# A change to a kernel

A Trainium2 kernel in raw Bass. Each change is traced through the code before it is run; then its result is given, and at the end why.

## The inputs

From the reference program:

~~~python
kernel_name = 'mk_prb_d1_jaxref_r8_3d8673'
~~~

The reference program's inputs, by name, type and shape:

~~~text
L0_attn_x: float32 [2, 1024, 256]
L0_attn_qkv_w: float32 [16, 48]
L0_attn_conv_w0: float32 [8, 1, 3, 3]
L0_attn_conv_b0: float32 [8]
L0_attn_conv_w1: float32 [8, 1, 3, 3]
L0_attn_conv_b1: float32 [8]
L0_attn_proj_w: float32 [16, 16]
L0_attn_proj_b: float32 [16]
L0_attn_ln_w: float32 [16]
L0_attn_ln_b: float32 [16]
L0_ffn_gate_weight: float32 [16, 256]
L0_ffn_e_score_correction_bias: float32 [16]
L0_ffn_gate_proj: float32 [16, 176, 256]
L0_ffn_up_proj: float32 [16, 176, 256]
L0_ffn_down_proj: float32 [16, 256, 176]
L0_ffn_shared_gate_w: float32 [352, 256]
L0_ffn_shared_up_w: float32 [352, 256]
L0_ffn_shared_down_w: float32 [256, 352]
~~~

## The kernel

This version passes the check below. Parts that the changes do not touch are left out, as marked.

~~~python
from contextlib import ExitStack
import concourse.bass as bass
from concourse import mybir
F32 = mybir.dt.float32
F32R = mybir.dt.float32r
I32 = mybir.dt.int32
ALU = mybir.AluOpType
ACT = mybir.ActivationFunctionType
AX = mybir.AxisListType
P = 128
B = 2
ROWS = 1024
H = 256
KT = H // P
T = B * ROWS
C = 16
TOK = H // C
WIN = 8
HD = C // 2
NE = 16
TOP = 6
I = 176
HALF = I // 2
SI = 2 * I
NBLK = 4
BT = T // NBLK
TILES = BT // P
SHARED = -(-SI // P)
UNITS = SHARED * NBLK
UP = 2 * KT * P
WTILE = UP + H
LN_EPS = 1e-5
COMBO = 3 * HD * P
NT = T * TOP // P + NE - 1
RT = NT + 1
KEEP = 8
REC = KT * 2 * I + 2 * H
XW = H + NE
RING = 7
LEAD = 4
LANES = 6
FLIGHT_AHEAD, FLIGHT = 2, 3
# ... lines 43 to 49 stand in the diff
DONE = {first: min(mark * TOP + NE - 1, NT) for first, mark in zip((0,) + MARKS[1:], MARKS[1:])}
C_QKV, C_PROJ, C_GATE = 0, 3 * C, 4 * C
C_ROW = C_GATE + KT * NE
R_BIAS, R_LNW, R_LNB, R_PB, R_CW, R_CB = 0, NE, NE + C, NE + 2 * C, NE + 3 * C, NE + 3 * C + 6 * HD
CONSTS = C_ROW + R_CB + 1
WARM_UP = 16
VISITS = C // 2
ROWS_AT = 6
QKV_JOBS = B * WIN * 2
EARLY_JOBS = QKV_JOBS // 2
# ... lines 60 to 86 stand in the diff
    return next((m for m in range(n - 1, -1, -1) if place_of(m) == place_of(n)), None)
# ... lines 88 to 94 stand in the diff
    if s not in range(5):
        return (), (), ()
    n = FIRST_JOBS + (0, 2, 4, 7, 10)[s]
    return ((n,), (), (n + 1,)) if s < 2 else ((n,), (n + 1,), (n + 2,))
def on_vector(n):
    return n >= EARLY_JOBS and n % 4 == 3
def job(n):
    if n < EARLY_JOBS:
        return 0, n // 2, n % 2
    return 1, n % WIN, (n - EARLY_JOBS) // WIN
class Tally:
    def __init__(self):
        self.n = 0
    def add(self, k=1):
        self.n += k
    def value(self):
        return self.n
def build(nc, x, wall, wexp, consts, out):
    ctx = ExitStack()
    with ctx:
        cursor = [16512]
        def at(name, shape, dt=F32, offset=None):
            size = 4
            for n in shape[1:]:
                size *= n
            if offset is None:
                offset = cursor[0]
                cursor[0] += -(-size // 32) * 32
            return nc.alloc_sbuf_tensor_at(name, shape, dt, offset=offset)
        def sem(name):
# ... lines 125 to 131 stand in the diff
        sc = at("sc", [P, HD * P])
        cst = at("cst", [P, CONSTS])
        ident = at("ident", [P, P])
        mask8 = at("mask8", [P, WIN])
        stats = at("stats", [P, TOK, 6])
        mv = at("mv", [P, TOK, 2])
        rstd = at("rstd", [P, TOK])
        expo = at("expo", [P, 8])
        idle = at("idle", [P, 1])
        gw = at("gw", [P, KT, 2 * NE], F32R)
        lane_f = at("lane_f", [P, 1])
# ... lines 143 to 150 stand in the diff
        raw_at = cursor[0]
        raw = at("raw", [P, SHARED, WTILE])
        w_lo = at("w_lo", [P, SHARED, WTILE], F32R, raw_at)
        w_hi = at("w_hi", [P, SHARED, WTILE], F32R)
        in_hi = at("in_hi", [P, 2, BT], F32R)
        zrow = at("zrow", [P, XW])
        assert cursor[0] <= after_q, cursor[0] - after_q
        cursor[0] = after_q
        xrow = at("xrow", [P, C * XW])
        t_at = cursor[0]
        xT_hi = at("xT_hi", [P, KT, T], F32R)
        xT_lo = at("xT_lo", [P, KT, T], F32R)
        after_t, cursor[0] = cursor[0], t_at
        xg = at("xg", [P, RING, XW])
        assert cursor[0] <= t_at + T * 4
        cursor[0] = t_at + T * 4
        y_s = at("y_s", [P, YRING, H])
        pblk = at("pblk", [P, P])
        prow = at("prow", [2, P], F32R)
        ones = at("ones", [2, P], F32R)
        mx = at("mx", [P, 2, P])
        assert cursor[0] <= t_at + 2 * T * 4
        cursor[0] = t_at + 2 * T * 4
        xgT = at("xgT", [P, 2, KT * P])
# ... lines 175 to 181 stand in the diff
        wrec = at("wrec", [P, NE * REC])
        after_w, cursor[0] = cursor[0], wrec_at + TAIL * REC * 4
        sil_at = cursor[0]
        sil = at("sil", [P, 2, BT])
        in_lo = at("in_lo", [P, 2, BT], F32R, sil_at)
        tri = at("tri", [P, P], F32R)
        all1 = at("all1", [P, P], F32R)
        selm = at("selm", [P, (TOK + len(MARKS)) * NE], F32R)
        ediag = at("ediag", [P, P], F32R)
        whole = at("whole", [P, (len(MARKS) + 1) * NE], I32)
        assert cursor[0] <= after_w, cursor[0] - after_w
        cursor[0] = after_w
        assert cursor[0] <= 229344, cursor[0]
        guA = [ctx.enter_context(nc.psum_tensor(f"gate{i}", [P, BT], F32)) for i in range(2)]
        guB = [ctx.enter_context(nc.psum_tensor(f"up{i}", [P, BT], F32)) for i in range(2)]
        ps_y = ctx.enter_context(nc.psum_tensor("ps_y", [P, TILES * H], F32))
# ... lines 198 to 204 stand in the diff
        xg_in = [sem(f"xg_in{i}") for i in range(RING)]
        put = [sem(f"put{i}") for i in range(YRING)]
        got = [sem(f"got{i}") for i in range(PLACES)]
        added = sem("added")
        masks, zeros, gen, stat = sem("masks"), sem("zeros"), sem("gen"), sem("stat")
        rstd_ok, shift_ok, xn_ok = sem("rstd_ok"), sem("shift_ok"), sem("xn_ok")
        proj_ok, gw_ok, blk_ok, tp, hi_ok, lo_ok = sem("proj_ok"), sem("gw_ok"), sem("blk_ok"), sem("tp"), sem("hi_ok"), sem("lo_ok")
        logit_ps, sig_in, sig_ok = sem("logit_ps"), sem("sig_in"), sem("sig_ok")
        qkv_ps, qkv_ok, qkv_odd = sem("qkv_ps"), sem("qkv_ok"), sem("qkv_odd")
        tables, tri_ok, sel_ok, prefix_ps, ediag_ok, erow_ps, rows_ok = (
            sem("tables"), sem("tri_ok"), sem("sel_ok"), sem("prefix_ps"), sem("ediag_ok"), sem("erow_ps"), sem("rows_ok"))
        slots_ok, weights_ok, norm_ok = sem("slots_ok"), sem("weights_ok"), sem("norm_ok")
        wsplit_hi, wsplit_lo = sem("wsplit_hi"), sem("wsplit_lo")
        g_ps, u_ps, sil_ok, m_ok, ihi_ok, ilo_ok, ilo_dve = (
            sem("g_ps"), sem("u_ps"), sem("sil_ok"), sem("m_ok"), sem("ihi_ok"), sem("ilo_ok"), sem("ilo_dve"))
        d_ok, y_ok = sem("d_ok"), sem("y_ok")
        xt_ps, xt_sb, gu_ps, gate_ok, mid_ok, it_ps, it_sb, yt_ps, y_sb = (
            sem("xt_ps"), sem("xt_sb"), sem("gu_ps"), sem("gate_ok"), sem("mid_ok"), sem("it_ps"), sem("it_sb"),
            sem("yt_ps"), sem("y_sb"))
        step, sub_ok, exp_ok, att_ok, attx_ok = sem("step"), sem("sub_ok"), sem("exp_ok"), sem("att_ok"), sem("attx_ok")
        at_ps, at_sb, z_ps, z_sb, sq_ok = sem("at_ps"), sem("at_sb"), sem("z_ps"), sem("z_sb"), sem("sq_ok")
        var_ok, dev_ok = sem("var_ok"), sem("dev_ok")
        row = cst[:, C_ROW:CONSTS]
        begins = sc[:, 0:5 * (PARTS + 1) * NE].rearrange("p (n e) -> p n e", n=5)
        seg = sc[:, HD * P - TOK * NE:]
        xw = xrow[:, :].rearrange("p (c w) -> p c w", w=XW)
        attT = qkv[:, 0:4096].rearrange("p (m h r) -> p m h r", h=2, m=16)
        Z = qkv[:, 4096:8192]
        xn2 = qkv[:, 8192:12288]
        SC, VAL, PAIR, GS, GR, BEAT, EIGHT, SUM, ONE, TWO = 0, 256, 512, 896, 960, 1024, 1280, 1408, 1536, 1792
        MORE, SAME, COUNT = 512, 768, 1024
        prodf = prod[:, :, :].rearrange("p a b -> p (a b)")
        def area(a, n):
            return prodf[:, a:a + n]
        def ce(a):
            return area(a, 256).rearrange("p (c e) -> p c e", e=NE)
        def lane_runs():
# ... lines 242 to 248 stand in the diff
            if FIRST_JOBS <= n < EARLY_JOBS:
                return misc[1][:, :]
            if n < FIRST_JOBS:
                return (misc[1][:, :], ps_y[:, 0:2 * H], ps_y[:, 2 * H:4 * H])[n]
            return (misc[1][:, :], misc[0][:, :], ps_y[:, 0:2 * H], ps_y[:, 2 * H:4 * H])[n % 4]
        def qkv_home(bt, i, jh, br):
            c0 = (bt * 2 + br) * COMBO
            home = qkv[:, c0:c0 + COMBO].rearrange("p (t d k) -> p t d k", t=3, d=HD)
            if br == 0:
                return home[:, :, :, i * 16 + jh * 8:i * 16 + jh * 8 + 8]
            return home.rearrange("p t d (j i) -> p i t d j", i=WIN)[:, i, :, :, jh * 8:jh * 8 + 8]
        def landed(engine, lanes, n):
            for i, lane in enumerate(lanes):
                if len(range(i, n, LANES)):
                    engine.wait_ge(lane, 16 * len(range(i, n, LANES)))
# ... lines 264 to 274 stand in the diff
                if b == b_of:
                    engine.dma_start(yacc[run, c0 * H:c1 * H].rearrange("p (c w) -> p c w", w=H),
                                     x[b].rearrange("(c r) w -> r c w", c=C)[r, c0:c1, :]).then_inc(x_in[n], 16)
        def store_out(engine, i, b, done):
            c0, c1 = OUT_CHUNKS[i]
            engine.wait_ge(norm_ok, (c1 - 1) // TILES + 1)
            engine.wait_ge(added, TOP * sum(first < c1 for first, _ in GROUPS))
            for run, b_of, r in lane_runs():
                if b_of == b:
                    engine.dma_start(out[b].rearrange("(c r) w -> r c w", c=C)[r, c0:c1, :],
                                     yacc[run, c0 * H:c1 * H].rearrange("p (c w) -> p c w", w=H)).then_inc(done, 16)
        block = ctx.enter_context(nc.Block())
        @block.sync
        def _(sp):
            for n in range(len(XCHUNKS)):
                load_x(sp, n, 0)
                if n == 0:
                    sp.dma_start(raw[:, 0, :], wall[0]).then_inc(raw_in[0], 16)
                if n == 1:
                    sp.dma_start(cst[:, :], consts).then_inc(cst_in, 16)
            for m in (1, 2):
# ... lines 296 to 311 stand in the diff
            sp.wait_ge(weights_ok, 1)
            sp.wait_ge(m_ok, UNITS)
            sp.dma_start(wrec[:, TAIL * REC:], wexp[:, TAIL * REC:]).then_inc(tail_in, 16)
            sp.wait_ge(qkv_ps, QKV_JOBS - WIN)
            def load_tile(t):
                if t in READY:
                    landed(sp, sent, READY[t])
                if t >= RING:
                    sp.wait_ge(mid_ok, t - RING + 1)
                sp.dma_start(xg[:, t % RING, :], xs_dram[t * P:(t + 1) * P, :]).then_inc(xg_in[t % RING], 16)
            def store_tile(t):
                sp.wait_ge(y_sb, t + 1)
                sp.dma_start(y_dram[t * P:(t + 1) * P, :], y_s[:, t % YRING, :]).then_inc(put[t % YRING], 16)
            for t in range(LEAD):
                load_tile(t)
            for t in range(NT + 2):
                if t + LEAD < NT:
# ... lines 329 to 336 stand in the diff
                if XN_AT <= t < XN_AT + 2 * 4:
                    sp.wait_ge(attx_ok, 16)
                    sp.wait_ge(xn_out, 16 * 8)
                    run, b, r = lane_runs()[t - XN_AT]
                    sp.dma_start(xn2[run, :], xn_dram[ROWS * b:ROWS * (b + 1), :].rearrange("(k m) w -> k (m w)", m=TOK)[r]
                                 ).then_inc(xn_in, 16)
            for i in range(len(OUT_CHUNKS)):
                store_out(sp, i, 0, out_sp)
            sp.wait_ge(out_sp, 16 * 4 * len(OUT_CHUNKS))
            for i in range(YRING):
                sp.wait_ge(put[i], 16 * len(range(i, NT, YRING)))
        @block.gpsimd
        def _(pool):
            nc.gpsimd.memset(ident[:, :], 0.0).then_inc(gen, 1)
            nc.gpsimd.memset(mask8[:, :], 1.0).then_inc(gen, 1)
            nc.gpsimd.memset(expo[:, :], -0.5).then_inc(gen, 1)
            nc.gpsimd.memset(zrow[:, :], 0.0).then_inc(zeros, 1)
            pool.wait_ge(gen, 3)
            nc.gpsimd.affine_select(out=ident[:, :], in_=ident[:, :], compare_op=ALU.not_equal, fill=1.0, base=0,
                                    pattern=[[-1, P]], channel_multiplier=1).then_inc(masks, 1)
            nc.gpsimd.affine_select(out=mask8[:, :], in_=mask8[:, :], compare_op=ALU.is_ge, fill=0.0, base=0,
                                    pattern=[[-C, WIN]], channel_multiplier=1).then_inc(gen, 1)
            pool.wait_ge(gen, 4)
            nc.gpsimd.affine_select(out=mask8[:, :], in_=mask8[:, :], compare_op=ALU.is_ge, fill=0.0, base=C - 1,
                                    pattern=[[C, WIN]], channel_multiplier=-1).then_inc(masks, 1)
            def power(q):
                c0, c1 = XCHUNKS[q]
                pool.wait_ge(stat, q + 1)
                nc.gpsimd.tensor_tensor(rstd[:, c0:c1], mv[:, c0:c1, 1], expo[:, 0:c1 - c0], ALU.pow).then_inc(rstd_ok, 1)
                pool.wait_ge(rstd_ok, q + 1)
                nc.gpsimd.tensor_tensor(mv[:, c0:c1, 0], mv[:, c0:c1, 0], rstd[:, c0:c1], ALU.mult).then_inc(shift_ok, 1)
            def split_lo(m):
                pool.wait_ge(wsplit_hi, m + 1)
                nc.gpsimd.tensor_tensor(w_lo[:, m, :], raw[:, m, :], w_hi[:, m, :].bitcast(F32), ALU.subtract
                                        ).then_inc(wsplit_lo, 1)
            def split_hi(m):
                pool.wait_ge(raw_in[m], 16)
                nc.gpsimd.tensor_copy(w_hi[:, m, :], raw[:, m, :]).then_inc(wsplit_hi, 1)
            def lo(u):
                pool.wait_ge(ihi_ok, u + 1)
                nc.gpsimd.tensor_tensor(in_lo[:, u % 2, :], sil[:, u % 2, :], in_hi[:, u % 2, :].bitcast(F32), ALU.subtract
                                        ).then_inc(ilo_ok, 1)
            nc.gpsimd.memset(prod[:, 1, 0:P], 1.0).then_inc(gen, 1)
            nc.gpsimd.memset(seg[:, :], 1.0).then_inc(gen, 1)
            nc.gpsimd.iota(lane_f[:, :], [[0, 1]], base=0, channel_multiplier=1,
                           allow_small_or_imprecise_dtypes=True).then_inc(tables, 1)
            pool.wait_ge(gen, 6)
            nc.gpsimd.affine_select(out=prod[:, 1, P:2 * P], in_=prod[:, 1, 0:P], compare_op=ALU.is_ge, fill=0.0, base=-1,
                                    pattern=[[1, P]], channel_multiplier=-1).then_inc(tables, 1)
            nc.gpsimd.memset(seg[:, :].rearrange("p (c e) -> p c e", e=NE)[:, :, 0:1], 0.0).then_inc(tables, 1)
            for q in range(len(XCHUNKS)):
                power(q)
            split_lo(0)
            for m in range(1, SHARED):
                split_hi(m)
                split_lo(m)
            for u in range(LO_POOL):
                lo(u)
            pool.wait_ge(first_zeros, 16)
            pool.wait_ge(xn_ok, C)
            pool.wait_ge(weights_ok, 1)
            for n in range(TOK * TOP):
                c, k = divmod(n, TOP)
# ... lines 400 to 408 stand in the diff
                if (n - PACED) * 3 // 5 > 0:
                    pool.wait_ge(mid_ok, (n - PACED) * 3 // 5)
                o = c * KEEP + k
                nc.gpsimd.indirect_dma_start(xs_dram[0:DONE[max(d for d in DONE if d <= c)] * P, :],
                                             bass.IndirectOffsetOnAxis(slot_i[:, o:o + 1], 0), xw[:, c, :], None
                                             ).then_inc(sent[n % LANES], 16)
            def stored(c):
                for i in range(YRING):
                    pool.wait_ge(put[i], 16 * len(range(i, DONE[c], YRING)))
            for n, (first, last, k) in enumerate(FETCHES):
                if k == 0 and first in DONE:
                    stored(first)
                if before_at(n) is not None:
                    pool.wait_ge(added, before_at(n) + 1)
                elif n >= FEW:
                    pool.wait_ge(att_ok, 2 * B)
                for c in range(first, last):
                    o, there = c * KEEP + k, (c - first) * H
                    nc.gpsimd.indirect_dma_start(places[place_of(n)][:, there:there + H], None,
                                                 y_dram[0:DONE[max(d for d in DONE if d <= first)] * P, :],
                                                 bass.IndirectOffsetOnAxis(slot_i[:, o:o + 1], 0)).then_inc(got[place_of(n)], 16)
        @block.scalar
        def _(act):
            def split_hi(m):
                act.wait_ge(raw_in[m], 16)
                nc.scalar.activation(w_hi[:, m, :], raw[:, m, :], ACT.Copy).then_inc(wsplit_hi, 1)
            def norm(n):
                act.wait_ge(shift_ok, [q for q in range(len(XCHUNKS)) if XCHUNKS[q][0] <= 2 * n][-1] + 1)
                for c in (2 * n, 2 * n + 1):
                    nc.scalar.activation(xw[:, c, 0:H], yacc[:, c * H:(c + 1) * H], ACT.Identity, bias=mv[:, c, 0:1],
                                         scale=rstd[:, c:c + 1]).then_inc(xn_ok, 1)
            def high(n):
                act.wait_ge(tp, n + 1)
                nc.scalar.activation(xT_hi[:, :, 2 * n * P:(2 * n + 2) * P].rearrange("p k (c l) -> p c k l", c=2),
                                     bank(n).rearrange("p (c k l) -> p c k l", c=2, k=KT), ACT.Copy).then_inc(hi_ok, 1)
            def qkv_store(n):
                bt, i, jh = job(n)
                act.wait_ge(qkv_ps, n + 1)
                src = job_bank(n)[:, 0:3 * C * WIN].rearrange("p (t r d j) -> p r t d j", t=3, r=2, j=WIN)
                for br in range(2):
                    last = nc.scalar.activation(qkv_home(bt, i, jh, br), src[:, br], ACT.Copy)
                last.then_inc(qkv_ok, 1)
            def exponentials(b):
                act.wait_ge(sub_ok, b + 1)
                nc.scalar.activation(sc[:, :], sc[:, :], ACT.Exp, scale=HD ** -0.5).then_inc(exp_ok, 1)
# ... lines 454 to 458 left out
            def hi(u):
                if u >= 2:
                    act.wait_ge(d_ok, u - 1)
                act.wait_ge(m_ok, u + 1)
# ... lines 463 to 465 left out
            nc.scalar.activation(idle[:, :], zrow[:, 0:1], ACT.Copy)
# ... lines 467 to 478 left out
            for u in range(UNITS):
                first, second, last = late_jobs(u - 2)
                for n in first:
                    qkv_store(n)
                if u >= UNITS - 2:
                    hi(u - 1)
                silu(u)
                if 0 < u < UNITS - 2:
                    hi(u - 1)
                for n in range(FIRST_JOBS) if u == 1 else second + last:
                    qkv_store(n)
            hi(UNITS - 1)
            act.wait_ge(d_ok, UNITS)
            zeros_left(act)
            act.wait_ge(rows_ok, 2)
            for n in range(EARLY_JOBS, QKV_JOBS):
                if not on_vector(n):
                    qkv_store(n)
# ... lines 497 to 520 left out
            def late_step(t):
                for b, piece in ATTX_AT.get(t, ()):
                    bt, br = divmod(b, 2)
                    if (b, piece) == (0, 0):
                        act.wait_ge(xn_out, 16 * 8)
                        landed(act, sent, TOK * TOP)
# ... lines 527 to 544 left out
                if t == NORM_AT:
                    act.wait_ge(var_ok, 1)
                    nc.scalar.activation(prod[:, 0, 0:2 * P], mx[:, :, :].rearrange("p h t -> p (h t)"), ACT.Sqrt).then_inc(dev_ok, 1)
                for j in PROJECTIONS_AT.get(t, ()):
# ... lines 549 to 551 left out
            act.wait_ge(d_ok, UNITS)
            columns(0)
            columns(1)
            for t in range(NT + 2):
                if t >= 2 and t - 1 not in EXP_AT and t - 2 not in EXP_AT:
                    middle(t - 2)
                if t < NT:
# ... lines 559 to 561 left out
                else:
                    if t >= 2:
                        result(t - 2)
                    if t + 2 < NT:
# ... lines 566 to 571 left out
        def _(pe):
# ... lines 573 to 584 left out
            def gate_logits(n):
                pe.wait_ge(lo_ok, n + 1)
                pe.wait_ge(gw_ok, 1)
                for c in (2 * n, 2 * n + 1):
                    for q, (xs, k) in enumerate((xs, k) for xs in (xT_hi, xT_lo) for k in range(KT)):
# ... lines 590 to 592 left out
            def qkv_job(n):
# ... lines 594 to 599 left out
                elif n < EARLY_JOBS:
                    before = n - 1 if n > FIRST_JOBS else 0
                else:
                    before = n - 4 if n >= EARLY_JOBS + 4 else EARLY_JOBS - 1
                if n == EARLY_JOBS + 1:
                    pe.wait_ge(rows_ok, 2)
                if n == EARLY_JOBS + 2:
                    pe.wait_ge(y_ok, NBLK)
                if before >= 0:
                    if on_vector(before):
                        pe.wait_ge(qkv_odd, (before - EARLY_JOBS) // 4 + 1)
                    else:
                        pe.wait_ge(qkv_ok, before + 1 - max(before + 1 - EARLY_JOBS, 0) // 4)
                for q, (xs, ws) in enumerate(((xT_hi, blk_hi), (xT_lo, blk_hi), (xT_hi, blk_lo))):
                    last = nc.tensor.matmul(job_bank(n)[:, 0:3 * C * WIN], xs[:, jh, 2 * i + bt:T:16], ws[:, :], start=(q == 0), stop=(q == 2))
                last.then_inc(qkv_ps, 1)
            def prefix():
                pe.wait_ge(tri_ok, 1)
                pe.wait_ge(sel_ok, 1)
                wide, marks = TOK * NE, len(MARKS)
                nc.tensor.matmul(misc[0][:, 0:wide + marks * NE], tri[:, :], selm[:, :], start=True, stop=False, skip_group_check=True)
                for j in range(TOK):
                    n = sum(j < mark for mark in MARKS)
                    nc.tensor.matmul(misc[0][:, wide + (marks - n) * NE:wide + marks * NE].rearrange("p (n e) -> p n e", e=NE),
                                     all1[:, :], selm[:, j * NE:(j + 1) * NE].unsqueeze(1).to_broadcast([P, n, NE]), start=False,
# ... lines 625 to 633 left out
            def gate_up(u, between):
                tile, b = u % SHARED, u // SHARED
                if u >= 2:
                    pe.wait_ge(m_ok, u - 1)
                pe.wait_ge(lo_ok, VISITS if b else 2)
                pe.wait_ge(wsplit_lo, tile + 1)
                for a, (ps, done) in enumerate(((guA[u % 2], g_ps), (guB[u % 2], u_ps))):
                    for k in range(KT):
                        w0 = (a * KT + k) * P
                        for q, (ws, xs) in enumerate(((w_hi, xT_hi), (w_hi, xT_lo), (w_lo, xT_hi))):
                            last = nc.tensor.matmul(ps[:, :], ws[:, tile, w0:w0 + P], xs[:, k, b * BT:(b + 1) * BT],
                                                    start=(k == 0 and q == 0), stop=(k == KT - 1 and q == 2))
                    last.then_inc(done, 1)
                    for n in late_jobs(between)[a]:
                        qkv_job(n)
            def down(u):
# ... lines 650 to 660 left out
                for t in range(TILES):
                    for q, (xs, ws) in enumerate(((in_hi, w_hi), (in_hi, w_lo), (in_lo, w_hi))):
# ... lines 663 to 677 left out
            for s in range(UNITS):
                if s + 2 < UNITS:
# ... lines 680 to 692 left out
            def gate_up_tile(t, record):
# ... lines 694 to 696 left out
                for k in range(KT):
                    last = nc.tensor.matmul(guA[t % 2][:, 0:2 * I], xgT[:, t % 2, k * P:(k + 1) * P],
                                            wrec[:, bass.ds(record + k * 2 * I, 2 * I)], start=(k == 0), stop=(k == KT - 1))
                last.then_inc(gu_ps, 1)
            def middle(t):
# ... lines 702 to 704 left out
                elif t == 0:
                    pe.wait_ge(qkv_ok, QKV_JOBS - EARLY_JOBS // 4)
                    pe.wait_ge(qkv_odd, EARLY_JOBS // 4)
# ... lines 708 to 711 left out
            def down_tile(t, record):
                pe.wait_ge(it_sb, t + 1)
                for k in range(2):
                    last = nc.tensor.matmul(ps_y[:, t % 2 * 2 * H:t % 2 * 2 * H + H], interT[:, t % 2, k * P:(k + 1) * P],
                                            wrec[0:HALF, bass.ds(record + KT * 2 * I + k * H, H)], start=(k == 0), stop=(k == 1))
# ... lines 717 to 726 left out
            def project(j):
# ... lines 728 to 732 left out
                nc.tensor.matmul(misc[j % 2][:, :], ones[:, :], prow[:, :].unsqueeze(1).to_broadcast([2, 4, P]),
# ... lines 734 to 741 left out
            pe.wait_ge(m_ok, UNITS)
            for n in range(EARLY_JOBS, QKV_JOBS):
# ... lines 744 to 746 left out
            pe.wait_ge(w_in, 16 * TAIL)
            pe.wait_ge(tail_in, 16)
            for t in range(NT + 2):
                if t < NT:
                    if t % 4 == 0:
                        group = sets[t // 4 % 2]
                        nc.tensor.load(group, w_row[0:1, t:t + 4])
                        for i in range(4):
                            held[t + i] = nc.tensor.snap(group[i], min_val=0, max_val=(NE - 1) * REC)
# ... lines 756 to 758 left out
                if t + 2 < NT:
                    columns(t + 2)
                if 1 <= t <= NT:
# ... lines 762 to 764 left out
                for j in PROJECTIONS_AT.get(t, ()):
                    project(j)
        @block.vector
        def _(dve):
# ... lines 769 to 801 left out
            def qkv_weights():
                dve.wait_ge(masks, 2)
                blk = area(PAIR, 3 * C * WIN)
                tt(blk.rearrange("p (c j) -> p c j", j=WIN),
                   cst[:, C_QKV:C_QKV + 3 * C].unsqueeze(2).to_broadcast([P, 3 * C, WIN]),
                   mask8[:, :].unsqueeze(1).to_broadcast([P, 3 * C, WIN]), ALU.mult)
# ... lines 808 to 811 left out
            def projection_weights():
                for a, part in enumerate((cst[:, C_PROJ:C_PROJ + C], row[:, R_PB:R_PB + C])):
# ... lines 814 to 820 left out
                tt(pblk[:, :].rearrange("p (j c) -> p j c", c=C),
                   cst[:, C_PROJ:C_PROJ + C].unsqueeze(1).to_broadcast([P, WIN, C]),
                   mask8[:, :].unsqueeze(2).to_broadcast([P, WIN, C]), ALU.mult)
# ... lines 824 to 831 left out
                nc.vector.tensor_tensor(prow[:, :].rearrange("p (j c) -> p j c", c=C), hi_row.unsqueeze(1).to_broadcast([2, WIN, C]),
                                        lo_row.unsqueeze(1).to_broadcast([2, WIN, C]), ALU.add).then_inc(proj_ok, 1)
            def dispatch_constants():
                dve.wait_ge(tables, 3)
                do(nc.vector.tensor_copy(all1[:, :], prod[:, 1, 0:P]))
                do(nc.vector.tensor_copy(selm[:, TOK * NE:], zrow[:, 0:len(MARKS) * NE]))
                do(nc.vector.tensor_copy(begins[:, 0, 0:NE], zrow[:, 0:NE]))
                nc.vector.tensor_copy(tri[:, :], prod[:, 1, P:2 * P]).then_inc(tri_ok, 1)
# ... lines 840 to 847 left out
            def ranks(values, n, dst):
                beats = area(BEAT, TOK * n * n).rearrange("p (c e f) -> p c e f", c=TOK, e=n)
                for e in range(n):
                    mine_e = values[:, :, e:e + 1]
                    if e:
                        do(nc.vector.tensor_tensor(beats[:, :, e, 0:e], values[:, :, 0:e],
                                                   mine_e.to_broadcast([P, TOK, e]), ALU.is_ge))
                    else:
                        settle()
                    do(nc.vector.tensor_tensor(beats[:, :, e, e:n], values[:, :, e:n],
                                               mine_e.to_broadcast([P, TOK, n - e]), ALU.is_gt))
# ... lines 859 to 862 left out
            def eights(values):
                settle()
                for c in range(TOK):
                    do(nc.vector.max(area(EIGHT + c * KEEP, KEEP), values[:, c, :]))
                    if c % 4 == 3:
                        yield
            def routing():
                dve.wait_ge(sig_ok, 1)
                do(nc.vector.tensor_tensor(ce(VAL), ce(SC), row[:, R_BIAS:R_BIAS + NE].unsqueeze(1).to_broadcast([P, TOK, NE]),
# ... lines 872 to 889 left out
                tt(v, v, gr.unsqueeze(2).to_broadcast([P, 64, 4]), ALU.mult)
# ... lines 891 to 893 left out
                sixth = area(EIGHT, KEEP * TOK).rearrange("p (c k) -> p c k", k=KEEP)[:, :, TOP - 1:TOP].to_broadcast([P, TOK, NE])
# ... lines 895 to 902 left out
                tt(ce(COUNT), ce(COUNT), area(SUM, TOK).unsqueeze(2).to_broadcast([P, TOK, NE]), ALU.add)
                settle()
                do(nc.vector.scalar_tensor_tensor(area(SAME, 256), area(COUNT, 256), TOP + 0.5, area(SAME, 256), ALU.is_lt, ALU.mult))
# ... lines 906 to 920 left out
                nc.vector.scalar_tensor_tensor(xw[:, :, H:XW], comb, 2.5, total.unsqueeze(2).to_broadcast([P, TOK, NE]), ALU.mult,
                                               ALU.mult).then_inc(weights_ok, 1)
                yield
                counts = misc[0][:, TOK * NE:(TOK + len(MARKS)) * NE]
# ... lines 925 to 949 left out
                def every(ap, n):
                    return ap[:, n * NE:(n + 1) * NE].unsqueeze(1).to_broadcast([P, TOK, NE])
# ... lines 952 to 954 left out
                for n, to in enumerate(beyond):
# ... lines 956 to 960 left out
                for n, to in enumerate(beyond):
# ... lines 962 to 1001 left out
            def tile_experts():
                dve.wait_ge(weights_ok, 1)
                dve.wait_ge(erow_ps, 1)
                nc.vector.tensor_scalar(w_row[:, :], misc[0][0:1, 384:384 + RT], float(REC), None, ALU.mult).then_inc(rows_ok, 1)
                nc.vector.tensor_scalar(e_row[:, :], misc[0][0:1, 384:384 + RT], float(H), None, ALU.add).then_inc(rows_ok, 1)
            def mult(u):
                dve.wait_ge(u_ps, u + 1)
                dve.wait_ge(sil_ok, u + 1)
                nc.vector.tensor_tensor(sil[:, u % 2, :], guB[u % 2][:, :], sil[:, u % 2, :], ALU.mult).then_inc(m_ok, 1)
# ... lines 1011 to 1032 left out
            def qkv_store(n):
                bt, i, jh = job(n)
                dve.wait_ge(qkv_ps, n + 1)
                src = job_bank(n)[:, 0:3 * C * WIN].rearrange("p (t r d j) -> p r t d j", t=3, r=2, j=WIN)
                for br in range(2):
                    last = nc.vector.tensor_copy(qkv_home(bt, i, jh, br), src[:, br])
                last.then_inc(qkv_odd, 1)
            def keys(ap, d):
                return ap.rearrange("p (d w k) -> p d k w", d=HD, k=WIN)[:, d]
            def attention():
                kwq = "p (k w q) -> p k w q"
                for b in range(2 * B):
                    if b < 2:
                        dve.wait_ge(qkv_ok, EARLY_JOBS)
                    else:
                        dve.wait_ge(qkv_ok, QKV_JOBS - EARLY_JOBS // 4)
                        dve.wait_ge(qkv_odd, EARLY_JOBS // 4)
                    q, k, vv = (qkv[:, b * COMBO + n * 1024:b * COMBO + (n + 1) * 1024] for n in range(3))
                    s = sc[:, :]
                    def score(d, but):
                        to = s if d == 0 else prod[:, d % 2, :]
                        qd = q.rearrange("p (d w q) -> p d w q", d=HD, q=WIN)[:, d]
                        tt(to.rearrange(kwq, k=WIN, q=WIN), qd.unsqueeze(1).to_broadcast([P, WIN, 16, WIN]),
                           keys(k, d).unsqueeze(3).to_broadcast([P, WIN, 16, WIN]), ALU.mult, but)
                    score(0, 0)
                    yield
                    for d in range(1, HD, 2):
# ... lines 1060 to 1064 left out
                        tt(s, s, prod[:, d % 2, :], ALU.add, 1 if d + 1 < HD else 0)
                        yield
                        if d + 1 < HD:
                            tt(s, s, prod[:, (d + 1) % 2, :], ALU.add)
# ... lines 1069 to 1076 left out
                    nc.vector.tensor_tensor(sk, sk, tm.unsqueeze(1).to_broadcast([P, WIN, P]), ALU.subtract).then_inc(sub_ok, 1)
# ... lines 1078 to 1080 left out
                    v3, q3, p3 = (a.rearrange("p (d w t) -> p d w t", d=HD, t=WIN) for a in (vv, q, prod[:, 0, :]))
                    v2, q2, p2 = (a.rearrange("p d w t -> p d (w t)") for a in (v3, q3, p3))
                    tt(q2, v2, taps[:, 1].unsqueeze(2).to_broadcast([P, HD, P]), ALU.mult)
                    yield
                    for t, (o, i) in ((0, (slice(1, 8), slice(0, 7))), (2, (slice(0, 7), slice(1, 8)))):
                        tt(p2, v2, taps[:, t].unsqueeze(2).to_broadcast([P, HD, P]), ALU.mult)
# ... lines 1087 to 1096 left out
                    tt(sk, sk, rs.unsqueeze(1).to_broadcast([P, WIN, P]), ALU.mult)
                    yield
                    def value(n, but):
                        pk = sk[:, n].rearrange("p (w q) -> p w q", q=WIN)
                        vk = vv.rearrange("p (d w k) -> p k d w", d=HD, k=WIN)[:, n]
                        tt(prod[:, n % 2, :].rearrange("p (d w q) -> p d w q", d=HD, q=WIN),
                           pk.unsqueeze(1).to_broadcast([P, HD, 16, WIN]), vk.unsqueeze(3).to_broadcast([P, HD, 16, WIN]),
                           ALU.mult, but)
                    for n in range(0, WIN, 2):
# ... lines 1106 to 1109 left out
                        tt(q, q, prod[:, 0, :], ALU.add, 1)
                        yield
                        settle()
                        if n + 2 < WIN:
                            do(nc.vector.tensor_tensor(q, q, prod[:, 1, :], ALU.add))
                        else:
                            nc.vector.tensor_tensor(q, q, prod[:, 1, :], ALU.add).then_inc(att_ok, 1)
# ... lines 1117 to 1142 left out
            dev, newton = prod[:, 0, 0:2 * P], prod[:, 1, 0:2 * P]
            def projected(j):
                dve.wait_ge(sq_ok, j + 1)
                nc.vector.tensor_tensor(Zt[:, 32 * j:32 * j + 32, :], misc[j % 2][:, :].rearrange("p (t c) -> p t c", c=C),
                                        row[:, R_LNW:R_LNW + C].unsqueeze(1).to_broadcast([P, 32, C]), ALU.mult).then_inc(z_sb, 1)
                do(nc.vector.tensor_reduce(var[:, 32 * j:32 * j + 32],
                                           xrow[:, j * 512:(j + 1) * 512].rearrange("p (t c) -> p t c", c=C), AX.X, ALU.add))
            def normalise():
# ... lines 1151 to 1160 left out
                do(nc.vector.tensor_scalar(newton, newton, -0.5, 1.5, ALU.mult, ALU.add))
                tt(dev, dev, newton, ALU.mult)
                yield
                dve.wait_ge(z_sb, 8)
                dve.wait_ge(xn_in, 16 * 8)
                xt = xn2.rearrange("p (t c) -> p t c", c=C)
                for b in range(NBLK):
                    some = slice(TILES * b, TILES * b + TILES)
                    part = Zt[:, :, some]
                    acc = yacc[:, b * 1024:(b + 1) * 1024].rearrange("p (c t) -> p c t", c=TILES)
                    tt(part, part, dev.unsqueeze(2).to_broadcast([P, 2 * P, TILES]), ALU.mult)
                    yield
                    tt(part, part, xt[:, :, some], ALU.add)
                    yield
                    settle()
                    dve.wait_ge(added, sums.value())
                    nc.vector.tensor_tensor(acc, acc, part.rearrange("p t c -> p c t"), ALU.add).then_inc(norm_ok, 1)
                    parts.add()
                    yield
            sums, parts = Tally(), Tally()
            def add_results(n):
                first, last, _ = FETCHES[n]
                acc = yacc[:, first * H:last * H]
                dve.wait_ge(got[place_of(n)], 16 * fetched(n))
                if sums.value():
                    dve.wait_ge(added, sums.value())
                if parts.value():
                    dve.wait_ge(norm_ok, parts.value())
                nc.vector.tensor_tensor(acc, acc, places[place_of(n)][:, 0:(last - first) * H], ALU.add).then_inc(added, 1)
                sums.add()
            route = routing()
            heads = attention()
            for u in range(-1, UNITS):
                if u >= 0:
                    mult(u)
                for _ in range(ROUTE_PLAN.get(u, 0)):
                    next(route, None)
                if u >= LO_POOL:
                    lo(u)
                if u % SHARED == 0 and u > 0:
                    y_sum(u // SHARED - 1)
                if u == ROWS_AT + 2:
                    assert next(route, None) is None
                    tile_experts()
                for _ in range(HEADS_PLAN.get(u, 0)):
# ... lines 1206 to 1215 stand in the diff
            sets = [[dve.alloc_register(f"weight_of{s}_{i}") for i in range(4)] for s in range(2)]
            dve.wait_ge(rows_ok, 2)
            for t in range(NT):
                if t % 4 == 0:
                    group = sets[t // 4 % 2]
                    nc.vector.load(group, e_row[0:1, t:t + 4])
                    held = [nc.vector.snap(r, min_val=H, max_val=H + NE - 1) for r in group]
                if t - 1 in EXP_AT:
                    tile_middle(t - 1)
                middle(t, held[t % 4])
                if t in EXP_AT:
                    tile_columns(t + 2)
                    if t >= 2:
                        tile_result(t - 2)
                    tile_middle(t - 1)
                for _ in range(attention_quota(t)):
                    next(heads)
                for j in PROJECTIONS_AT.get(t - 1, ()):
                    projected(j)
                for n in ADD_AT.get(t, ()):
                    add_results(n)
                if t >= NORM_AT:
                    next(late)
            assert next(heads, None) is None
            for i, _ in enumerate(late):
                if i % 2:
                    add_results(sums.value())
            for n in range(sums.value(), len(FETCHES)):
                add_results(n)
EXP_AT = {next(t for t in range(1, NT) if quota_until(t - 1) >= sum(WINDOW_OPS[:b]) + 17 - AHEAD): b for b in range(2 * B)}
def kernel(**inputs):
    import numpy as np
    import concourse.bacc as bacc
    from concourse.bass_utils import run_bass_kernel_spmd as run
    a = {k: np.asarray(v) for k, v in inputs.items()}
    def tiles_up(w):
        w = np.concatenate([w, np.zeros((-len(w) % P, H), w.dtype)])
        return w.reshape(-1, P, KT, P).transpose(0, 3, 2, 1)
    def tiles_down(w):
        w = np.concatenate([w, np.zeros((-len(w) % P, H), w.dtype)])
        return w.reshape(-1, P, H)
    g = tiles_up(a["L0_ffn_shared_gate_w"])
    u = tiles_up(a["L0_ffn_shared_up_w"])
    d = tiles_down(a["L0_ffn_shared_down_w"].T)
    wall = np.ascontiguousarray(np.concatenate([g.reshape(SHARED, P, KT * P), u.reshape(SHARED, P, KT * P), d], axis=2))
# ... lines 1261 to 1264 left out
    wexp = np.ascontiguousarray(np.concatenate([both, low], axis=2).reshape(P, NE * REC))
# ... lines 1266 to 1274 left out
    arrays = {"x": np.ascontiguousarray(a["L0_attn_x"]), "wall": wall, "wexp": wexp, "consts": consts}
    args = [nc.dram_tensor(k, v.shape, mybir.dt.from_np(v.dtype), kind="ExternalInput").ap() for k, v in arrays.items()]
    o = nc.dram_tensor("out", (B, ROWS, H), F32, kind="ExternalOutput").ap()
# ... lines 1278 to 1280 left out
~~~

## The check

Each version is built for the chip and then run in the instruction-level simulator with its race detector on. The run must end, and the outputs must be finite and agree with the reference within bounds. A version can fail by a data race, a semaphore race, a deadlock, NaN or inf, wrong values, a read of memory that it has not written, or a refusal by the build. The simulator fills memory that was never written with NaN and refuses most reads of bytes that still belong to an earlier tile.

## Change 1, to the kernel above

~~~diff
--- before.py
+++ after.py
@@ -43,7 +43,8 @@
 PACED = 40
 YRING = 4
 WINDOW_OPS = (41, 41, 41, 41)
-AHEAD = 12
+AHEAD = 16
+SENT_BY = 32
 MARKS = (5, 9, 12, 14, 15, 16)
 PARTS = 7
 READY = {0: MARKS[0] * TOP, MARKS[0] * TOP - NE + 1: MARKS[1] * TOP, MARKS[1] * TOP - NE + 1: TOK * TOP}
@@ -60,27 +61,27 @@
 FIRST_JOBS = 3
 LO_POOL = 2
 ROUTE_PLAN = {-1: 22, 0: 1, 1: 17, 2: 14, 3: 12, 4: 12}
-HEADS_PLAN = {7: 1, 8: 2, 11: 2}
+HEADS_PLAN = {7: 2, 8: 3, 9: 2, 10: 3, 11: 2}
 TAIL = NE - 2
 XCHUNKS = ((0, 4), (4, 10), (10, 16))
 OUT_CHUNKS = ((0, 4), (4, 8), (8, 12), (12, 15), (15, 16))
-ATTX_AT = {37: ((0, 0),), 38: ((0, 1),), 39: ((0, 2),), 40: ((0, 3),), 41: ((1, 0),), 42: ((1, 1),), 43: ((1, 2),), 44: ((1, 3),),
-           63: ((2, 0),), 64: ((2, 1),), 65: ((2, 2),), 66: ((2, 3),), 83: ((3, 0), (3, 1)), 84: ((3, 2), (3, 3))}
+ATTX_AT = {40: ((0, 0),), 41: ((0, 1),), 42: ((0, 2),), 43: ((0, 3),), 44: ((1, 0),), 45: ((1, 1),), 46: ((1, 2),), 47: ((1, 3),),
+           62: ((2, 0),), 63: ((2, 1),), 64: ((2, 2),), 65: ((2, 3),), 81: ((3, 0), (3, 1)), 82: ((3, 2), (3, 3))}
 TRANSPOSES_AT = {50: (0,), 51: (1,), 52: (2,), 53: (3,), 54: (4,), 55: (5,), 56: (6,), 57: (7,),
-                 85: (8, 9), 86: (10, 11), 87: (12, 13), 88: (14, 15)}
-XN_AT = 85
-XN_OUT_AT = 19
-ZEROS_AT = 4
+                 84: (8, 9), 85: (10, 11), 86: (12, 13), 87: (14, 15)}
+XN_AT = 84
+XN_OUT_AT = 32
+ZEROS_AT = 6
 ZT = 3
-PROJECTIONS_AT = {89 + j: (j,) for j in range(8)}
-NORM_AT = 98
+PROJECTIONS_AT = {88 + j: (j,) for j in range(8)}
+NORM_AT = 97
 GROUPS = ((0, 3), (3, 6), (6, 9), (9, 12), (12, 14), (14, 15), (15, 16))
 WIDE = 3
 FETCHES = tuple((first, last, k) for first, last in GROUPS for k in range(TOP))
-FEW, PLACES = 3, 6
+FEW, PLACES = 4, 7
 ADD_AT = {}
-for _n in range(20):
-    ADD_AT.setdefault((77 if _n < 9 else 78) + 14 * _n // 9, []).append(_n)
+for _n in range(24):
+    ADD_AT.setdefault(76 + 14 * _n // 9, []).append(_n)
 def place_of(n):
     return n % FEW if n < 2 * FEW else n % PLACES
 def before_at(n):
@@ -88,7 +89,7 @@
 def fetched(n):
     return sum(last - first for first, last, _ in (FETCHES[m] for m in range(n + 1) if place_of(m) == place_of(n)))
 def quota_until(t):
-    return min(sum(WINDOW_OPS) - AHEAD, (19 * t + 9) // 10)
+    return min(sum(WINDOW_OPS) - AHEAD, 7 * min(t, SENT_BY) // 4 + (19 * max(t - SENT_BY, 0) + 9) // 10)
 def attention_quota(t):
     return quota_until(t + 1) - quota_until(t)
 def late_jobs(s):
@@ -125,7 +126,6 @@
             return ctx.enter_context(nc.semaphore(name))
         xn_dram = nc.dram_tensor("xn_dram", [T, H], F32).ap()
         xs_dram = nc.dram_tensor("xs_dram", [NT * P, XW], F32).ap()
-        z_dram = nc.dram_tensor("z_dram", [ZT * P, XW], F32).ap()
         y_dram = nc.dram_tensor("y_dram", [NT * P, H], F32).ap()
         yacc = at("yacc", [P, TOK * H])
         prod = at("prod", [P, 2, HD * P])
@@ -143,8 +143,11 @@
         slot_i = at("slot_i", [P, KEEP * TOK], I32)
         w_row = at("w_row", [1, RT], I32)
         e_row = at("e_row", [1, RT], I32)
+        blk_at = cursor[0]
         blk_hi = at("blk_hi", [P, 3 * C * WIN], F32R)
         blk_lo = at("blk_lo", [P, 3 * C * WIN], F32R)
+        spare = at("spare", [P, WIDE * H], F32, blk_at)
+        assert cursor[0] == blk_at + 4 * WIDE * H
         q_at = cursor[0]
         qkv = at("qkv", [P, 2 * B * COMBO])
         after_q, cursor[0] = cursor[0], q_at + 2 * COMBO * 4
@@ -175,7 +178,7 @@
         gate_s = at("gate_s", [P, 2, I])
         inter_s = at("inter_s", [P, 2, I])
         interT = at("interT", [HALF, 2, 2 * P])
-        gat = at("gat", [P, FEW, WIDE * H])
+        gat = at("gat", [P, FEW - 1, WIDE * H])
         assert cursor[0] <= after_t, cursor[0] - after_t
         cursor[0] = after_t
         wrec_at = cursor[0]
@@ -198,7 +201,7 @@
         misc = [ctx.enter_context(nc.psum_tensor(f"misc{i}", [P, 512], F32)) for i in range(2)]
         x_in = [sem(f"x_in{i}") for i in range(len(XCHUNKS))]
         cst_in, xn_out = sem("cst_in"), sem("xn_out")
-        first_zeros, spare_zeros, more_zeros, last_zeros = sem("first_zeros"), sem("spare_zeros"), sem("more_zeros"), sem("last_zeros")
+        first_zeros, more_zeros = sem("first_zeros"), sem("more_zeros")
         xn_in, out_sp, out_act, w_in, tail_in = sem("xn_in"), sem("out_sp"), sem("out_act"), sem("w_in"), sem("tail_in")
         raw_in = [sem(f"raw_in{i}") for i in range(SHARED)]
         sent = [sem(f"sent{i}") for i in range(LANES)]
@@ -242,7 +245,7 @@
             return [(slice(32 * a + b, 32 * a + 32, 2), b, slice(a, 64, 4)) for a in range(4) for b in range(B)]
         def by_lane(table, b, r):
             return table[ROWS * b:ROWS * (b + 1), :].rearrange("(c r) w -> r c w", c=C)[r]
-        places = [gat[:, i, :] for i in range(FEW)] + [sc[:, 0:WIDE * H]] + [prod[:, i, H:H + WIDE * H] for i in range(2)]
+        places = [gat[:, i, :] for i in range(FEW - 1)] + [spare[:, :], sc[:, 0:WIDE * H]] + [prod[:, i, H:H + WIDE * H] for i in range(2)]
         def bank(n):
             return (misc[1][:, :], ps_y[:, 0:2 * H], ps_y[:, 2 * H:4 * H])[n % 3]
         def job_bank(n):
@@ -264,11 +267,9 @@
         def zero_tiles(engine, t0, t1, done):
             engine.dma_start(xs_dram[t0 * P:t1 * P, :].rearrange("(t p) w -> p t w", p=P),
                              zrow[:, :].unsqueeze(1).to_broadcast([P, t1 - t0, XW])).then_inc(done, 16)
-        def copy_zeros(engine, t, done):
-            engine.dma_start(xs_dram[t * P:(t + ZT) * P, :], z_dram).then_inc(done, 16)
         def zeros_left(engine):
-            for done in (first_zeros, spare_zeros):
-                engine.wait_ge(done, 16)
+            engine.wait_ge(first_zeros, 16)
+            engine.wait_ge(more_zeros, 16 * ((NT - DONE[0]) // ZT))
         def load_x(engine, n, b_of):
             c0, c1 = XCHUNKS[n]
             for run, b, r in lane_runs():
@@ -296,16 +297,11 @@
                 sp.dma_start(raw[:, m, :], wall[m]).then_inc(raw_in[m], 16)
             sp.wait_ge(zeros, 1)
             zero_tiles(sp, 0, DONE[0], first_zeros)
-            sp.dma_start(z_dram.rearrange("(t p) w -> p t w", p=P), zrow[:, :].unsqueeze(1).to_broadcast([P, ZT, XW])
-                         ).then_inc(spare_zeros, 16)
-            for u in range(2, 2 + TAIL // 2):
-                sp.wait_ge(m_ok, u + 1)
-                for e in (2 * u - 4, 2 * u - 3):
-                    sp.dma_start(wrec[:, e * REC:(e + 1) * REC], wexp[:, e * REC:(e + 1) * REC]).then_inc(w_in, 16)
-            sp.wait_ge(spare_zeros, 16)
-            for n, t in enumerate(range(DONE[0], DONE[MARKS[1]], ZT)):
-                sp.wait_ge(m_ok, 2 + TAIL // 2 + n // 2)
-                copy_zeros(sp, t, more_zeros)
+            for e in range(TAIL):
+                sp.dma_start(wrec[:, e * REC:(e + 1) * REC], wexp[:, e * REC:(e + 1) * REC]).then_inc(w_in, 16)
+            for n, t in enumerate(range(DONE[0], NT, ZT)):
+                sp.wait_ge(m_ok, ZEROS_AT + n * (UNITS - ZEROS_AT) // ((NT - DONE[0]) // ZT))
+                zero_tiles(sp, t, t + ZT, more_zeros)
             sp.wait_ge(d_ok, UNITS)
             sp.wait_ge(erow_ps, 1)
             sp.wait_ge(rows_ok, 2)
@@ -329,8 +325,6 @@
                     load_tile(t + LEAD)
                 if t >= 2:
                     store_tile(t - 2)
-                if t - ZEROS_AT in range(0, (NT - DONE[MARKS[1]]) // ZT):
-                    copy_zeros(sp, DONE[MARKS[1]] + (t - ZEROS_AT) * ZT, last_zeros)
                 if t - XN_OUT_AT in range(2 * 4):
                     run, b, r = lane_runs()[t - XN_OUT_AT]
                     sp.dma_start(by_lane(xn_dram, b, r), xw[run, :, 0:H]).then_inc(xn_out, 16)
@@ -400,9 +394,7 @@
                 if n % (4 * TOP) == 0:
                     pool.wait_ge(slots_ok, c // 4 + 1)
                 if n == MARKS[1] * TOP:
-                    pool.wait_ge(more_zeros, 16 * ((DONE[MARKS[1]] - DONE[0]) // ZT))
-                if n == MARKS[2] * TOP:
-                    pool.wait_ge(last_zeros, 16 * ((NT - DONE[MARKS[1]]) // ZT))
+                    pool.wait_ge(more_zeros, 16 * ((NT - DONE[0]) // ZT))
                 landed_one = n - (FLIGHT_AHEAD if n < PACED else FLIGHT)
                 if landed_one >= 0:
                     pool.wait_ge(sent[landed_one % LANES], 16 * (landed_one // LANES + 1))
@@ -1206,10 +1198,10 @@
                     next(heads)
             y_sum(NBLK - 1)
             zeros_left(dve)
-            for i in range(AHEAD - sum(HEADS_PLAN.values())):
-                if i % 2 == 0 and i < EARLY_JOBS // 2:
-                    qkv_store(EARLY_JOBS + 4 * (i // 2) + 3)
+            for i in range(EARLY_JOBS // 4):
+                qkv_store(EARLY_JOBS + 4 * i + 3)
                 next(heads)
+            assert AHEAD == sum(HEADS_PLAN.values()) + EARLY_JOBS // 4
             dve.wait_ge(qkv_ps, QKV_JOBS)
             projection_weights()
             late = normalise()
~~~

### Trace

1. The diff in order.
- AHEAD 12→16; new SENT_BY=32.
- HEADS_PLAN, ATTX_AT, TRANSPOSES_AT, XN_AT, XN_OUT_AT, ZEROS_AT, PROJECTIONS_AT, NORM_AT and ADD_AT are retimed; FEW 3→4, PLACES 6→7.
- `quota_until` gets two slopes.
- `z_dram` is gone; `spare` is laid over `blk_hi`/`blk_lo`; `gat` uses FEW-1.
- `spare_zeros` and `last_zeros` go; `zeros_left` waits on `more_zeros`.
- `places` gains `spare` at index 3.
- SP loads `wrec` records 0..13 without `m_ok` waits and zeroes tiles from `zrow` directly.
- Pool waits `more_zeros` once. Vector's job 19..31 loop is rewritten, with an assert.

2. Constants. NT = 2048*6/128+15 = 111, UNITS = 12, EARLY_JOBS = 16. DONE zips (0,9,12,14,15,16) with (9,12,14,15,16), giving {0:69, 9:87, 12:99, 14:105, 15:111}. Zero pieces number (111-69)/3 = 14, tiles 69..71 up to 108..110, with no remainder.

3. Can a scatter meet a zero write? Scatters n<54 (c<9) declare tiles 0:69, zeroed under `first_zeros`, which Pool awaits. At n=54 Pool waits `more_zeros` 16*14=224, the total of all 14 DMAs. Only the full total is awaited, so partial increments cannot mislead. Loads of tile 39 and up wait `landed(sp, sent, 96)`, after that Pool wait. Closed.

4. Is `zrow` overwritten while being read? It lies in the second half of `qkv`, written by jobs 16 and up. Scalar runs `zeros_left(act)` before its late stores and Vector runs `zeros_left(dve)` before job 19. Both now wait for 224 as well as `first_zeros`. All direct readers of `zrow` by DMA are counted. Closed.

5. Can the SP waits hang? The piece waits are 6 + n*6//14: n=0 gives 6, n=7 gives 9, n=13 gives 11, below UNITS. `m_ok` advances from Vector `mult`, which does not need these zero DMAs. Pool at n=54 also needs `mid_ok` 8. Tiles 0..14 need only 30 scatters by READY[0], so they can run. No cycle.

6. `wrec` without `m_ok` waits. `wrec_at` is set after `cursor[0] = after_t`, and `sil`, `in_lo`, `tri` and the rest begin at `wrec_at + TAIL*REC*4`, record 14. Records 0..13 have no printed tenant. The tail DMA keeps its `weights_ok` and `m_ok` waits. PE waits `w_in` 16*14, the exact total. The removed waits guarded no overlap.

7. `spare`: 384 columns twice is 3072 bytes, and 3*256*4 = 3072, so the assert holds and the space does not grow. Who writes and reads it? Fetch 3 writes it with no `added` wait, but follows `stored(0)`: tiles 0..68 put. Those tiles need PE `middle(0)`, which waits for all `qkv_ok` and `qkv_odd`, hence after the last `blk_hi`/`blk_lo` matmul. Ordered.

8. Places. n=0..3 use 0..3, n=4..7 reuse them after `added` 1..4, n=8,9,10 use 1,2,3 after m=5,6,7, n=11 is place 4 (`sc`) with no predecessor and waits `att_ok` 4, n=12,13 are the `prod` places, and n=14 is place 0 after m=4. `got` has 7 entries, `fetched` uses the same map. Net semaphore count falls by one.

9. Attention count. HEADS_PLAN sums to 12, plus 4 is 16 = AHEAD. `quota_until(0)`=0, at 32 it is 56, at 80 it is 56+921//10=148; 16+148=164 = the sum of WINDOW_OPS. The rewritten stores are 19, 23, 27, 31, as before. The first head at u=7 waits `qkv_ok` 16; Scalar stores 13..15 at u=6.

10. EXP_AT: thresholds 1, 42, 83, 124 give t = 2, 25, 47, 69. For t=2, Vector has taken 17 steps after iteration 0, so `sub_ok` can arrive. Scalar does `middle(0)` at 2, Vector `tile_middle(1)` and `tile_middle(2)`, Scalar skips exactly those at 3 and 4. Vector does columns 4 and result 0. Each tile is handled once.

11. ATTX. Windows finish in Vector iterations 14, 36, 58 and 79; Scalar asks at 40, 44, 62 and 81. At 40 Scalar awaits `xn_out` 128, whose last DMA SP issues in iteration 39 after `store_tile(37)`. `result(37)` belongs to Scalar's iteration 39, so it precedes. The wait is tight but satisfiable; the same step's `sent` wait needs only `mid_ok` 33.

12. ATTX (1,3) now falls on t=47, which is in EXP_AT. Would `late_step` be skipped by the `else:` branch there? The call is in left-out lines 566 to 571; nothing printed shows it inside the branch. This stays a residual risk.

13. End. `attx_ok` 16 follows Scalar t=82; SP XN and PE transposes ask at 84. Projections run 88..95, Vector `projected` 89..96, `late` from 97. That makes 14 calls before the loop ends; the printed tail of `normalise` has one yield plus 4*3=13, so one earlier yield is needed, in left-out lines 1151 to 1160. Steps precede `dev_ok` there, with Scalar's `Sqrt` in between, but the count cannot be settled.

14. Adds: n=0 at 76, n=9 at 90, n=22 at 110. n=23 maps to 111, outside range(111), but the remainder loops start at `sums.value()`=23, so it is done. Fetch 0 needs tile 68, stored by SP at 70; fetch 11 needs `att_ok` 4 by iteration 79, its add is at 93; fetch 18 needs tile 86, stored at 88, its add at 104. No cycle.

15. `projection_weights` now runs after 16 attention steps instead of 12. Could its scratch hit a live `prod` or row maximum? Its scratch and the home of `tm` are in left-out lines; the printed writes go to `pblk` and `prow`, apart from `sc` and `prod`. No printed conflict.

16. Weighing. No printed line gives a race, missing zero or cycle. The riskiest new access is fetch 3 into `spare`, closed by `stored(0)` together with PE's `qkv_ok`/`qkv_odd` waits in `middle(0)`. Remaining doubt sits with t=47, the `late` yield count and the scratch of step 15. The forecast is a pass.

Verdict before the run: it passes the check (chance of passing: 76 in 100).

### Result

The version passed the check. It also gave the right result on a Trainium2 chip.

## Why change 1 passed

A near version deadlocked:

~~~text
DeadlockException: Deadlock detected!
simulate(): machine quiescent with 8 timeline(s) still parked — deadlock:
  Core 0: ACT waits for DVE, DVE waits for ACT.
  Core 0: ACT is stuck at I-2590 (Activation, kernel.py:527): att_ok (Sem192) is 3 and must be >= 4. DVE I-9751 (TensorTensor, kernel.py:1108) would add 1, but comes 4 instructions after I-9740, where DVE is stuck.
  Core 0: DVE is stuck at I-9740 (EventSemaphore, just before kernel.py:1115): gate_ok (Sem183) is 82 and must be >= 83. ACT I-2597 (Activation, kernel.py:498) would add 1, but comes 4 instructions after I-2590, where ACT is stuck; 28 more instructions would add to it.
[cut]
~~~

From that version to this one:

~~~diff
--- before.py
+++ after.py
@@ -82,5 +82,5 @@
 ADD_AT = {}
 for _n in range(24):
-    ADD_AT.setdefault(75 + 14 * _n // 9, []).append(_n)
+    ADD_AT.setdefault(76 + 14 * _n // 9, []).append(_n)
 def place_of(n):
     return n % FEW if n < 2 * FEW else n % PLACES
@@ -90,5 +90,5 @@
     return sum(last - first for first, last, _ in (FETCHES[m] for m in range(n + 1) if place_of(m) == place_of(n)))
 def quota_until(t):
-    return min(sum(WINDOW_OPS) - AHEAD, 8 * min(t, SENT_BY) // 5 + (19 * max(t - SENT_BY, 0) + 9) // 10)
+    return min(sum(WINDOW_OPS) - AHEAD, 7 * min(t, SENT_BY) // 4 + (19 * max(t - SENT_BY, 0) + 9) // 10)
 def attention_quota(t):
     return quota_until(t + 1) - quota_until(t)
~~~

The easiest break is the circular order between attention and the Scalar steps. `ATTX_AT` puts `(3, 0), (3, 1)` at 81, and that work needs `att_ok` 4. Vector adds the fourth only in the last of its 164 attention steps. Before its steps in iteration t, it needs the gate of tile t.

The near version has `8 * min(t, SENT_BY) // 5`, which gives 51 at 32. Then `quota_until(82)` is 146 and `quota_until(83)` is 148, so window four ends in iteration 82. The message shows that cycle. ACT is parked on `att_ok` 3 of 4, and DVE on `gate_ok` 82 of 83, the gate of tile 82. Each engine's missing increment comes later in the other's program.

This version has `7 * min(t, SENT_BY) // 4`, which gives 56 at 32, and 56 + 921 // 10 = 148 at 80. Window four ends in iteration 79, which needs only `gate_ok` 80, so the wait at 81 can be met. The rule comes from the code and the message: an in-order engine must not wait for work that the other engine placed behind a wait on an increment that comes later in its own program. The shift of `ADD_AT` from 75 to 76 also differs, but the message does not involve it.

The trace in hindsight. The forecast was right. Step 11 decided it: windows end in iterations 14, 36, 58 and 79, against requests at 40, 44, 62 and 81. It did not work out the deadline, which the near run puts at iteration 81. Steps 4, 7 and 8 close the reuse of `zrow` and `spare` from printed waits. Steps 12, 13 and 15 rested on left-out lines: the call at t=47, the earlier yield in `normalise` and the scratch of `projection_weights`. The simulator pass settles that none of these fails there, and the chip gave the right result.

To carry over. When a change retimes attention steps against fixed request tiles, compute the Vector iteration in which each window ends. Check that this iteration's own gate wait comes before the Scalar request that needs the window.
